# A change to a kernel

A Trainium2 kernel in raw Bass. Each change is traced through the code before it is run; then its result is given, and at the end why.

## The inputs

From the reference program:

~~~python
kernel_name = 'mk_xattn_ffn_d1_seqx_r8_d8a6bd'
~~~

The reference program's inputs, by name, type and shape:

~~~text
x: float32 [4, 512, 128]
ctx_1024: float32 [4, 154, 128]
mask_SxS2_ik0: int32 [512, 154]
L0_xattn_Wq: float32 [128, 128]
L0_xattn_bq: float32 [128]
L0_xattn_Wk: float32 [128, 128]
L0_xattn_bk: float32 [128]
L0_xattn_Wv: float32 [128, 128]
L0_xattn_bv: float32 [128]
L0_xattn_Wo: float32 [128, 128]
L0_xattn_bo: float32 [128]
L0_ffn_Wg: float32 [128, 16]
L0_ffn_W1: float32 [16, 128, 256]
L0_ffn_b1: float32 [16, 256]
L0_ffn_W11: float32 [16, 128, 256]
L0_ffn_b11: float32 [16, 256]
L0_ffn_W2: float32 [16, 256, 128]
L0_ffn_b2: float32 [16, 128]
L0_ffn_Ws1: float32 [128, 512]
L0_ffn_bs1: float32 [512]
L0_ffn_Ws11: float32 [128, 512]
L0_ffn_bs11: float32 [512]
L0_ffn_Ws2: float32 [512, 128]
L0_ffn_bs2: float32 [128]
~~~

## The kernel

This version passes the check below. Parts that the changes do not touch are left out, as marked.

~~~python
from contextlib import ExitStack
import concourse.bass as bass
from concourse import mybir
ALU = mybir.AluOpType
ACT = mybir.ActivationFunctionType
AX = mybir.AxisListType
F32 = mybir.dt.float32
F32R = mybir.dt.float32r
BF16 = mybir.dt.bfloat16
I32 = mybir.dt.int32
U32 = mybir.dt.uint32
P = 128
B, S, D = 4, 512, 128
# ... lines 14 to 16 left out
NG, HG = 4, 4
NE, H = 16, 256
NX = 18
NT = B * S // P
QT = S // P
TOK = B * S
EPS = 1e-5
MASKED = -float(2 ** 100)
BIG = 1e30
TILES = 2 * TOK // P + NE
SLOTS = TILES * P
XW = D + 2
TB = 8
NB = 3 * NE
C_ID = 0
C_MQ = 128
C_MK = 129
C_SELM = 130
C_SELO = 134
C_EPS = 138
C_DESC = 139
C_UP = 155
C_T128 = 283
C_LT = 299
C_TILE = 555
C_SPARE = C_TILE + TILES
C_DEST = C_SPARE + TILES
C_QUAD = C_DEST + 2 * NT
# ... lines 45 to 57 stand in the diff
        self.eng, self.sem, self.base, self.i, self.per, self.k = eng, sem, 0, 0, 0, 0
    def then(self, ins):
        self.k += 1
        ins.then_inc(self.sem, 1)
        self.eng.wait_ge(self.sem, self.i * self.per + (self.base + self.k))
    def enter(self, i, per, first):
# ... lines 64 to 67 left out
def reach(eng, sem, i, per, k):
    if isinstance(i, int) and i * per + k <= 0:
        return
    eng.wait_ge(sem, i * per + k)
def first_of(i):
    return isinstance(i, int) and i == 0
# ... lines 74 to 80 stand in the diff
            return stack.enter_context(nc.sbuf_tensor(name, shape, dt))
        def sem(name):
            return stack.enter_context(nc.semaphore(name))
        slot_dram = nc.dram_tensor("slot_rows", (SLOTS, XW), F32, kind="Internal").ap()
        result_dram = nc.dram_tensor("result_rows", (2 * TOK + SLOTS, D), F32, kind="Internal").ap()
        cst = sb("cst", [P, C_END])
        vec = sb("vec", [P, V_END])
        xs = sb("xs", [P, NT, D])
        x_hi, x_lo = sb("x_hi", [P, TOK], F32R), sb("x_lo", [P, TOK], F32R)
        bn, mv = sb("bn", [P, NT, 6]), sb("mv", [P, NT, 2])
        std, rstd, nmr = sb("std", [P, NT]), sb("rstd", [P, NT]), sb("nmr", [P, NT])
        xr = [sb("xr0", [P, NT, XW])]
        lg = sb("lg", [P, NT, NE])
        on_t = sb("on_t", [P, S])
        xn_b, lgt = on_t[:, :].rearrange("p (q d) -> p q d", q=QT), on_t[0:NE, :]
        zero = sb("zero", [P, XW])
# ... lines 97 to 106 stand in the diff
        mq_b, mk_b, mkl_b = sa("mq_b", [P, QT, SK], BF16), sa("mk_b", [P, S], BF16), sa("mkl_b", [32, S], BF16)
        wq_hi, wq_lo = sa("wq_hi", [P, NG * P], F32R), sa("wq_lo", [P, NG * P], F32R)
        wk_hi, wk_lo = sa("wk_hi", [P, NG * P], F32R), sa("wk_lo", [P, NG * P], F32R)
        wv_hi, wv_lo = sa("wv_hi", [P, D], F32R), sa("wv_lo", [P, D], F32R)
        mbq, mbk = sa("mbq", [P, NG]), sa("mbk", [P, NG])
        mpad = sa("mpad", [P, 2, QT, P])
        vx, vl = sa("vx", [P, NH, 32]), sa("vl", [P, NG, HG, 32])
        setup = ExitStack()
        def ss(name, shape, dt=F32):
            return setup.enter_context(nc.sbuf_tensor(name, shape, dt))
        wq_raw, wk_raw, wv_raw = ss("wq_raw", [P, NG * P]), ss("wk_raw", [P, NG * P]), ss("wv_raw", [P, D])
        mq_raw, mk_raw, mkl_raw = ss("mq_raw", [P, QT, SK], I32), ss("mk_raw", [P, S], I32), ss("mkl_raw", [32, S], I32)
        key_on = ss("key_on", [P, QT, SK])
        row_any, row_inv = ss("row_any", [P, QT]), ss("row_inv", [P, QT])
        setup.close()
        c_hi, c_lo = sa("c_hi", [P, CW], F32R), sa("c_lo", [P, CW], F32R)
        k_part, k_stack = sa("k_part", [P, 2, SKP], F32R), sa("k_stack", [P, 2, SKP])
        ks, ksl = sa("ks", [P, NH, SKP], F32R), sa("ksl", [P, NG, HG, 32], F32R)
        v_all = sa("v_all", [P, 2, D])
        q_part, qs = sa("q_part", [P, 2, S], F32R), sa("qs", [P, NG, S], F32R)
        tokens = ExitStack()
        xn = tokens.enter_context(nc.sbuf_tensor("xn", [P, NT, D], F32))
        tokens.close()
        pf = sa("pf", [P, RP, S])
        o_s = sa("o_s", [P, S])
# ... lines 132 to 138 stand in the diff
        sel = sb("sel", [P, NT, NE], BF16)
        count, tiles, first_tile, end_tile = (sb(n, [P, NE]) for n in ("count", "tiles", "first_tile", "end_tile"))
        scr, scr2 = sb("scr", [P, NE, NE]), sb("scr2", [P, NT, NE])
        slot_f, slot = sb("slot_f", [P, 2, NT]), sb("slot", [P, 2, NT], U32)
        te_f, te = sb("te_f", [1, TILES]), sb("te", [1, TILES], I32)
# ... lines 144 to 150 stand in the diff
        def sh(name, shape, dt=F32):
            return shared.enter_context(nc.sbuf_tensor(name, shape, dt))
# ... lines 153 to 168 stand in the diff
         k_part_done, k_stack_done, ks_done, ksl_done, v_mm, v_done, rinv_done, vx_done, vl_done, q_mm,
# ... lines 170 to 187 stand in the diff
        block = stack.enter_context(nc.Block())
        @block.sync
        def _(sp):
            sp.dma_start(xs[:, :, :], x).then_inc(ld_x, 16)
            sp.dma_start(cst[:, :], consts).then_inc(ld_c, 16)
            sp.dma_start(vec[:, :], bias_cols).then_inc(ld_c, 16)
            for dst, src in ((wk_raw, wk), (wv_raw, wv), (wq_raw, wq), (bor, bo_rows), (wg_s, wg), (wo_s, wo),
                             (bvr, bv_rows)):
                sp.dma_start(dst[:, :], src).then_inc(ld_w, 16)
            sp.dma_start(mq_raw[:, :, :], mask_q).then_inc(ld_m, 16)
            sp.dma_start(mk_raw[:, :], mask_k).then_inc(ld_m, 16)
# ... lines 199 to 225 stand in the diff
                for k in range(2):
                    rows = result_dram[k * TOK + c * S:k * TOK + c * S + S, :].rearrange("(t p) d -> p t d", p=P)
                    sp.dma_start(xr[k][:, QT * c:QT * c + QT, 0:D], rows).then_inc(ld_r[c], 16)
            for c in range(B):
                sp.wait_ge(out_done, c + 1)
                sp.dma_start(out[:, QT * c:QT * c + QT, :], xs[:, QT * c:QT * c + QT, :]).then_inc(stored, 16)
            sp.wait_ge(zeroed, 16)
            sp.wait_ge(stored, 16 * B)
        @block.vector
        def _(dve):
# ... lines 236 to 267 left out
            def batch_norm(b, nb):
# ... lines 269 to 271 left out
                dve.scalar_tensor_tensor(out=nmr[:, 0:QT], in0=mv[:, 0:QT, 0], scalar=-1.0, in1=rstd[:, 0:QT],
                                         op0=ALU.mult, op1=ALU.mult).then_inc(ln_step, 1)
# ... lines 274 to 279 left out
            def batch_low(b, nb):
                reach(dve, turned_hi, b, 1, nb + 1)
                tok = bass.ds((b + nb) * S, S)
                dve.tensor_tensor(x_lo[:, tok], ps[:, T_, :], x_hi[:, tok].bitcast(F32), ALU.subtract).then_inc(turned_lo, 1)
            def batch_logits(b, nb):
                reach(dve, lgt_turned, b, 1, nb + 1)
                dve.tensor_copy(lg[:, bass.ds((b + nb) * QT, QT), :],
                                ps[:, T_, 0:QT * NE].rearrange("p (t e) -> p t e", e=NE)).then_inc(lg_done, 1)
            def low_block(c):
                dve.wait_ge(xhi_done, c + 1)
                dve.tensor_tensor(x_lo[:, c * S:(c + 1) * S], ps[:, X_[c], :],
                                  x_hi[:, c * S:(c + 1) * S].bitcast(F32), ALU.subtract).then_inc(xlo_done, 1)
# ... lines 292 to 302 left out
            weights = ((wk_hi, wk_lo, wk_raw), (wv_hi, wv_lo, wv_raw), (wq_hi, wq_lo, wq_raw), (wg_hi, wg_lo, wg_s))
# ... lines 304 to 325 left out
            def add_bias(q):
                rows = xs[:, :, :].rearrange("p (b q) d -> p b q d", q=QT)[:, :, q, :]
# ... lines 328 to 330 left out
            def key_stack(b, m):
                reach(dve, k_part_done, b, 4, m + 1)
                reach(dve, ks_done, b, 16, 4 * m - 4)
                dve.scalar_tensor_tensor(out=k_stack[:, m % 2, :], in0=ps[:, Q_, 0:SKP],
                                         scalar=vec[:, V_BK + m % 4:V_BK + m % 4 + 1], in1=k_part[:, m % 2, :].bitcast(F32),
                                         op0=ALU.add, op1=ALU.subtract).then_inc(k_stack_done, 1)
            def q_stack(b, m):
                reach(dve, q_part_done, b, 4, m + 1)
                reach(dve, st_mm, b, 20, 5 * m + 5 - 20)
                dve.scalar_tensor_tensor(out=qs[:, m % 4, :], in0=ps[:, Q_, :],
                                         scalar=vec[:, V_BQ + m % 4:V_BQ + m % 4 + 1], in1=q_part[:, m % 2, :].bitcast(F32),
                                         op0=ALU.add, op1=ALU.subtract).then_inc(qs_done, 1)
# ... lines 343 to 348 left out
            def normalize(b, m):
# ... lines 350 to 355 left out
                dve.tensor_tensor(on[:, :, 32 * (m % 4):32 * (m % 4) + 32].rearrange("p q (j d) -> p q j d", d=DK),
                                  o[:, :, :, 0:DK], rinv[:, :, :].unsqueeze(3).to_broadcast([P, QT, HG, DK]),
                                  ALU.mult).then_inc(on_done, 1)
            def context_low(b, nb):
                reach(dve, ctx_hi_done, b, 1, nb + 1)
                dve.tensor_tensor(c_lo[:, :], ctx_s[:, bass.ds(b + nb, 1), :].rearrange("p a n -> p (a n)"),
                                  c_hi[:, :].bitcast(F32), ALU.subtract).then_inc(ctx_split, 1)
            def value_rows(b, nb):
# ... lines 364 to 366 left out
                dve.tensor_tensor(v_all[:, :, :], ps[:, M_, 0:2 * D].rearrange("p (a n) -> p a n", a=2),
                                  bvr[:, :].unsqueeze(1).to_broadcast([P, 2, D]), ALU.add).then_inc(v_done, 1)
            def add_attention(b, nb):
                reach(dve, x1_mm, b, 1, nb + 1)
                tiles = bass.ds((b + nb) * QT, QT)
                dve.tensor_tensor(xs[:, tiles, :], ps[:, T_, :].rearrange("p (q d) -> p q d", q=QT), xs[:, tiles, :],
                                  ALU.add).then_inc(x1_done, 1)
# ... lines 374 to 446 left out
            dve.tensor_tensor(m2[:, :], m2[:, :], m1[:, :], ALU.subtract).then_inc(ex_in, 1)
            dve.tensor_tensor(sel[:, :, :], one1[:, :, :], one2[:, :, :], ALU.add).then_inc(sel_done, 1)
# ... lines 449 to 475 left out
            def linear_half(k):
                u = k % 4
                dve.wait_ge(b_mm, k + 1)
                dve.wait_ge(silu_done, k + 1)
                reach(dve, hlo_done, 0, 0, k - 3)
                dve.scalar_tensor_tensor(out=f_h[:, k % 4, :], in0=ps[:, AB_ + 2 * (k % 2) + 1, :],
                                         scalar=vec[:, V_B11 + u:V_B11 + u + 1], in1=f_s[:, k % 2, :],
                                         op0=ALU.add, op1=ALU.mult).then_inc(h_done, 1)
            def h_low(k):
                dve.wait_ge(hhi_done, k + 1)
                reach(dve, w2_mm, 0, 0, k - 3)
                dve.tensor_tensor(h_lo[:, k % 4, :], f_h[:, k % 4, :], h_hi[:, k % 4, :].bitcast(F32),
                                  ALU.subtract).then_inc(hlo_done, 1)
            def add_shared(c):
                dve.wait_ge(ytt_mm, c + 1)
                rows = xs[:, QT * c:QT * c + QT, :]
                dve.tensor_tensor(rows, ps[:, c % 2, :].rearrange("p (q d) -> p q d", q=QT), rows,
                                  ALU.add).then_inc(x2_done, 1)
            def bias_step(k):
# ... lines 495 to 498 left out
                elif k == 1:
                    ins = dve.tensor_scalar(b_all[:, :], b_part[:, :], mask, None, ALU.mult)
                elif k in (4, 8):
                    ins = dve.tensor_scalar(b_sel[:, :], b_part[:, :], mask, None, ALU.mult)
                elif k in (5, 9):
                    ins = dve.tensor_tensor(b_all[:, :], b_all[:, :], b_sel[:, :], ALU.add)
                else:
                    ins = dve.tensor_tensor(b_raw[:, :], b_raw[:, :], b_part[:, :], ALU.subtract)
                ins.then_inc(b_step, 1)
            def tile_experts():
                link(dve.tensor_tensor(end_tile[:, :], first_tile[:, :], tiles[:, :], ALU.add))
                grid = [1, NE, NE]
                for c in range(0, TILES, NE):
# ... lines 512 to 518 stand in the diff
                tile_row = cst[0:NB, C_TILE:C_TILE + TILES]
                link(dve.tensor_scalar(from_row[:, :], tile_row, first_row[:, 0:1], None, ALU.is_ge))
                dve.scalar_tensor_tensor(out=tile_one[:, :], in0=tile_row, scalar=end_row[:, 0:1], in1=from_row[:, :],
                                         op0=ALU.is_lt, op1=ALU.mult).then_inc(tile_known, 1)
            dve.wait_ge(ld_b, 16)
            for k in range(16 + 10):
                if k < 16:
                    linear_half(k)
                if k < 10:
                    bias_step(k)
                if k == 12:
                    tile_experts()
                if 2 <= k < 18:
# ... lines 532 to 593 stand in the diff
                link(dve.tensor_tensor(rows, rows, xr[0][:, QT * c:QT * c + QT, 0:D], ALU.add))
                dve.tensor_tensor(rows, rows, xr[1][:, QT * c:QT * c + QT, 0:D], ALU.add).then_inc(out_done, 1)
        @block.gpsimd
        def _(pool):
            def key_stacks(b, m):
                reach(pool, k_stack_done, b, 4, m + 1)
                reach(pool, st_mm, b, 20, 5 * m + 5 - 20)
                apart(pool, pool_passed)
                for j in range(HG):
                    pool.tensor_scalar(ks[:, HG * (m % 4) + j, :], k_stack[:, m % 2, :],
                                       cst[:, C_SELM + j:C_SELM + j + 1],
                                       cst[:, C_SELO + j:C_SELO + j + 1], ALU.mult, ALU.add).then_inc(ks_done, 1)
                reach(pool, ks_done, b, 16, 4 * m + 4)
                apart(pool, pool_passed)
                pool.tensor_copy(ksl[:, m % 4, :, :],
                                 ks[:, HG * (m % 4):HG * (m % 4) + HG, P:SKP].bitcast(F32)).then_inc(ksl_done, 1)
            def values(b, m):
                reach(pool, v_done, b, 1, m // 4 + 1)
                reach(pool, pv_mm, b, 20, 5 * m + 5 - 20)
                apart(pool, pool_passed)
                cols = slice(32 * (m % 4), 32 * (m % 4) + 32)
                pool.tensor_copy(vx[:, HG * (m % 4):HG * (m % 4) + HG, 0:DK],
                                 v_all[:, 0, cols].rearrange("p (h d) -> p h d", d=DK)).then_inc(vx_done, 1)
                pool.tensor_tensor(vl[:, m % 4, :, 0:DK],
# ... lines 618 to 641 stand in the diff
            key_stacks(0, 1)
            values(0, 0)
            batch(0)
# ... lines 645 to 653 stand in the diff
                for k in range(2):
# ... lines 655 to 670 stand in the diff
                act.activation(std[:, 0:n], mv[:, 0:n, 1], ACT.Sqrt, bias=cst[:, C_EPS:C_EPS + 1]).then_inc(ln_std, 1)
            def batch_std(b, nb):
                reach(act, ln_var, b, 1, nb + 2)
                std_dev(QT)
            def batch_high(b, nb):
                reach(act, turned_mm, b, 1, nb + 1)
                apart(act, act_passed)
                act.activation(x_hi[:, bass.ds((b + nb) * S, S)], ps[:, T_, :], ACT.Copy)
                act.activation(xr[0][:, bass.ds((b + nb) * QT, QT), 0:D], xn_b[:, :, :], ACT.Copy).then_inc(turned_hi, 1)
            def batch_logits(b, nb):
                reach(act, lgt_mm, b, 1, nb + 1)
                act.activation(lgt[:, :], ps[0:NE, T_, :], ACT.Copy).then_inc(lgt_done, 1)
            def high_block(c):
                act.wait_ge(xt_done, c + 1)
                act.activation(x_hi[:, c * S:(c + 1) * S], ps[:, X_[c], :], ACT.Copy).then_inc(xhi_done, 1)
# ... lines 686 to 695 left out
            def k_hi(b, m):
                reach(act, k_mm, b, 4, m + 1)
                reach(act, k_stack_done, b, 4, m - 1)
                act.activation(k_part[:, m % 2, :], ps[:, Q_, 0:SKP], ACT.Identity, bias=mbk[:, m % 4:m % 4 + 1],
                               scale=cst[:, C_MK:C_MK + 1]).then_inc(k_part_done, 1)
            def q_hi(b, m):
                reach(act, q_mm, b, 4, m + 1)
                reach(act, qs_done, b, 4, m - 1)
                act.activation(q_part[:, m % 2, :], ps[:, Q_, :], ACT.Identity, bias=mbq[:, m % 4:m % 4 + 1],
                               scale=cst[:, C_MQ:C_MQ + 1]).then_inc(q_part_done, 1)
            def q_max_rows(b, m):
                reach(act, mt_mm, b, 4, m + 1)
                act.activation(qs[96:128, m % 4, :], ps[96:128, M_, :], ACT.Copy).then_inc(qmax_done, 1)
# ... lines 709 to 713 left out
            def context_high(b, nb):
# ... lines 715 to 717 left out
                act.activation(c_hi[:, :], ctx_s[:, bass.ds(b + nb, 1), :].rearrange("p a n -> p (a n)"),
                               ACT.Copy).then_inc(ctx_hi_done, 1)
            def outputs(b, g):
                reach(act, pv_mm, b, 20, 5 * g + 5)
                reach(act, ot_mm, b, 4, g)
                act.activation(o_s[:, :], ps[:, O_, :], ACT.Copy).then_inc(os_done, 1)
            def turned_outputs(b, nb):
                reach(act, ont_mm, b, 1, nb + 1)
                reach(act, x1_mm, b, 1, nb)
                act.activation(on_t[:, :], ps[:, T_, :], ACT.Copy).then_inc(ont_done, 1)
# ... lines 728 to 771 left out
            act.activation(xr[1][:, :, 0:D], xr[0][:, :, 0:D], ACT.Copy).then_inc(copied, 1)
            act.wait_ge(ex_in, 1)
            act.activation(ex[:, :], m2[:, :], ACT.Exp).then_inc(ex_done, 1)
            def silu(k):
# ... lines 776 to 778 left out
                act.activation(f_s[:, k % 2, :], ps[:, AB_ + 2 * (k % 2), :], ACT.Silu,
                               bias=vec[:, V_B1 + u:V_B1 + u + 1]).then_inc(silu_done, 1)
            def h_high(k):
                act.wait_ge(h_done, k + 1)
                reach(act, w2_mm, 0, 0, k - 3)
                act.activation(h_hi[:, k % 4, :], f_h[:, k % 4, :], ACT.Copy).then_inc(hhi_done, 1)
            def sums(c):
                act.wait_ge(w2_mm, 4 * c + 4)
                reach(act, ytt_mm, 0, 0, c)
                act.activation(yt[:, :], ps[:, c % 2, :], ACT.Identity, bias=vec[:, V_BS2:V_BS2 + 1]).then_inc(yt_done, 1)
            for k in range(16 + 8):
                if k < 16:
                    silu(k)
                if 2 <= k < 18:
# ... lines 793 to 826 stand in the diff
                pe.matmul(out_ap, w_hi_ap, m_hi_ap, start=start, stop=False)
                pe.matmul(out_ap, w_hi_ap, m_lo_ap, start=False, stop=False)
                return pe.matmul(out_ap, w_lo_ap, m_hi_ap, start=False, stop=stop)
            def turn_block(c):
                pe.wait_ge(xn_done, c + 1)
                for q in range(QT):
                    last = pe.transpose(ps[:, X_[c], P * q:P * q + P], xn[:, QT * c + q, :], ident)
# ... lines 834 to 836 left out
            def keys(b, m):
# ... lines 838 to 840 left out
                split_mm(ps[:, Q_, 0:SKP], wk_hi[:, w], wk_lo[:, w], c_hi[:, 0:SKP], c_lo[:, 0:SKP]).then_inc(k_mm, 1)
            def queries(b, m):
# ... lines 843 to 845 left out
                split_mm(ps[:, Q_, :], wq_hi[:, w], wq_lo[:, w], x_hi[:, tok], x_lo[:, tok]).then_inc(q_mm, 1)
# ... lines 847 to 914 left out
            def logits(b, nb):
# ... lines 916 to 919 left out
                split_mm(ps[0:NE, T_, :], wg_hi[:, :], wg_lo[:, :], x_hi[:, tok], x_lo[:, tok]).then_inc(lgt_mm, 1)
# ... lines 921 to 1006 left out
            def first(k):
# ... lines 1008 to 1010 left out
                for m, done in ((0, a_mm), (1, b_mm)):
                    cols = slice(H * m + P * u, H * m + P * u + P)
                    split_mm(ps[:, AB_ + 2 * (k % 2) + m, :], w[:, e, 0, cols], w[:, e, 1, cols], x_hi[:, tok],
                             x_lo[:, tok]).then_inc(done, 1)
            def second(k):
                pe.wait_ge(hlo_done, k + 1)
# ... lines 1017 to 1019 left out
                cols = slice(2 * H + P * (k % 2), 2 * H + P * (k % 2) + P)
                last = split_mm(ps[:, c % 2, :], w[:, e, 0, cols], w[:, e, 1, cols], h_hi[:, k % 4, :], h_lo[:, k % 4, :],
                                start=k % 4 == 0, stop=k % 4 == 3)
                last.then_inc(w2_mm, 1)
            def turn_sums(c):
                pe.wait_ge(yt_done, c + 1)
                for q in range(QT):
                    last = pe.transpose(ps[:, c % 2, P * q:P * q + P], yt[:, P * q:P * q + P], ident)
                last.then_inc(ytt_mm, 1)
            def rank_rows():
# ... lines 1030 to 1033 left out
                for t in range(NT - 1):
                    n = NT - 1 - t
                    last = pe.matmul(ps[:, RANK_, NE * (t + 1):NT * NE].rearrange("p (a e) -> p a e", e=NE), one_b[:, :],
                                     sel[:, t:t + 1, :].to_broadcast([P, n, NE]), start=False, stop=True,
# ... lines 1038 to 1042 left out
            rank_rows()
            for k in range(2, 16 + LAG + 2):
                if k < 16:
                    first(k)
                if LAG <= k < 16 + LAG:
                    second(k - LAG)
# ... lines 1049 to 1112 stand in the diff
    import numpy as np
    c = np.zeros((P, C_END), np.float32)
    p = np.arange(P)
    c[:, C_ID:C_ID + P] = np.eye(P)
    c[:, C_MQ] = p // 32 == 1
    c[:, C_MK] = p // 32 == 2
# ... lines 1119 to 1137 left out
def kernel(x, ctx_1024, mask_SxS2_ik0, L0_xattn_Wq, L0_xattn_bq, L0_xattn_Wk, L0_xattn_bk, L0_xattn_Wv, L0_xattn_bv,
# ... lines 1139 to 1143 left out
    def stacked(w):
        return np.tile(np.asarray(w).T.reshape(D, NG, 1, 32), (1, 1, 4, 1)).reshape(D, NG * P)
    def stacked_bias(v):
        return np.tile(np.asarray(v).reshape(NG, 1, 32), (1, 4, 1)).reshape(NG, P).T
    def halves(w):
        return np.stack([w[..., 0:H], w[..., H:2 * H]])
    ctx_t = np.zeros((D, B, CW), np.float32)
    c = np.asarray(ctx_1024).transpose(2, 0, 1)
    ctx_t[:, :, 0:SK] = c
    for j in range(HG):
        ctx_t[:, :, SKP + 32 * j:SKP + 32 * j + SK - P] = c[:, :, P:SK]
# ... lines 1155 to 1166 stand in the diff
        "wq": stacked(L0_xattn_Wq),
        "wk": stacked(L0_xattn_Wk),
        "wv": np.asarray(L0_xattn_Wv).T,
        "wo": np.asarray(L0_xattn_Wo).T,
        "mask_q": mask.reshape(QT, P, SK).transpose(1, 0, 2),
        "mask_k": mask.T[0:P],
        "mask_kl": mask_kl,
        "bias_cols": np.concatenate([stacked_bias(L0_xattn_bq), stacked_bias(L0_xattn_bk), b1, b11,
                                     np.asarray(L0_ffn_bs2)[:, None]], axis=1),
# ... lines 1176 to 1183 stand in the diff
    nc = bacc.Bacc("TRN2", target_bir_lowering=False, num_devices=1)
    aps = [nc.dram_tensor(name, a.shape, mybir.dt.from_np(a.dtype), kind="ExternalInput").ap()
           for name, a in arrays.items()]
    out = nc.dram_tensor("out", (P, NT, D), F32, kind="ExternalOutput").ap()
    build(nc, *aps, out)
    r = run_bass_kernel_spmd(nc, [arrays], core_ids=[0])
    return r.results[0]["out"].transpose(1, 0, 2).reshape(B, S, D)
~~~

## The check

Each version is built for the chip and then run in the instruction-level simulator with its race detector on. The run must end, and the outputs must be finite and agree with the reference within bounds. A version can fail by a data race, a semaphore race, a deadlock, NaN or inf, wrong values, a read of memory that it has not written, or a refusal by the build. The simulator fills memory that was never written with NaN and refuses most reads of bytes that still belong to an earlier tile.

## Change 1, to the kernel above

~~~diff
--- before.py
+++ after.py
@@ -45,13 +45,14 @@
 C_PART = C_QUAD + HG
 C_EXP = C_PART + 3
 C_END = C_EXP + NE
-V_BQ, V_BK, V_B1, V_B11, V_BS2 = 0, 4, 8, 44, 80
-V_END = 81
-NPRE = 14
+V_BQ, V_BK, V_B1, V_B11, V_BS2 = 0, 4, 8, 12, 16
+V_END = 17
 CW = SKP + P
-BW = 2 * H + D
 WE = 2 * H + 2 * D
+WU = 2 * H + 4
 RP = 5
+RW = 6
+RH = 3
 LAG = 4
 class Chain:
     def __init__(self, eng, sem):
@@ -74,7 +75,7 @@
 def apart(eng, passed):
     eng.sem_inc(passed, 1)
 def build(nc, x, ctx_t, wq, wk, wv, wo, mask_q, mask_k, mask_kl, bias_cols, bv_rows, bo_rows, wg, b_rows,
-          w_ffn, consts, out):
+          w_shared, w_up, w_down, consts, out):
     stack = ExitStack()
     with stack:
         def sb(name, shape, dt=F32):
@@ -97,10 +98,11 @@
         wg_s, wg_hi, wg_lo = sb("wg_s", [P, NE]), sb("wg_hi", [P, NE], F32R), sb("wg_lo", [P, NE], F32R)
         w_raw = sb("w_raw", [P, 2, WE])
         up_b, one_b = sb("up_b", [P, P], BF16), sb("one_b", [P, P], BF16)
+        w = sb("w", [P, 2, 2, WE], F32R)
+        wd = sb("wd", [P, NE, 2 * D])
         attention = ExitStack()
         def sa(name, shape, dt=F32):
             return attention.enter_context(nc.sbuf_tensor(name, shape, dt))
-        sa("weights_before", [P, NPRE, 2, WE])
         bor, row_nan = sa("bor", [P, D]), sa("row_nan", [P, QT])
         wo_s, bvr, ctx_s = sa("wo_s", [P, D]), sa("bvr", [P, D]), sa("ctx_s", [P, B, CW])
         identb, repb = sa("identb", [P, P], BF16), sa("repb", [32, HG, 32], BF16)
@@ -132,7 +134,6 @@
         rinv = sa("rinv", [P, QT, HG])
         on = sa("on", [P, QT, D])
         attention.close()
-        w = sb("w", [P, NX, 2, WE], F32R)
         xr.append(sb("xr1", [P, NT, XW]))
         top, one1, one2 = (sb(n, [P, NT, NE]) for n in ("top", "one1", "one2"))
         m1, m2, mi, g1, g2, ex = (sb(n, [P, NT]) for n in ("m1", "m2", "mi", "g1", "g2", "ex"))
@@ -144,7 +145,7 @@
         first_row, end_row, from_row = sb("first_row", [NB, 1]), sb("end_row", [NB, 1]), sb("from_row", [NB, TILES])
         tile_one = sb("tile_one", [NB, TILES], BF16)
         b_raw, b_part, b_all, b_sel = (
-            sb("b_raw", [NB, BW]), *(sb(n, [NB, BW], BF16) for n in ("b_part", "b_all", "b_sel")))
+            sb("b_raw", [NB, D]), *(sb(n, [NB, D], BF16) for n in ("b_part", "b_all", "b_sel")))
         xg = sb("xg", [P, 2, 4, XW])
         yt = on_t
         shared = ExitStack()
@@ -153,16 +154,16 @@
         f_s, f_h = sh("f_s", [P, 2, S]), sh("f_h", [P, 4, S])
         h_hi, h_lo = sh("h_hi", [P, 4, S], F32R), sh("h_lo", [P, 4, S], F32R)
         shared.close()
-        xg_hi, xg_lo = sb("xg_hi", [P, 2, 4 * P], F32R), sb("xg_lo", [P, 2, 4 * P], F32R)
+        wu = sb("wu", [P, RW, WU])
+        x_t = sb("x_t", [P, 2, 4 * P])
         gate, dest = sb("gate", [P, TB]), sb("dest", [P, TB], U32)
-        e_s, e_h = sb("e_s", [P, 2, H]), sb("e_h", [P, 2, H])
-        e_hi, e_lo = sb("e_hi", [P, 2, H], F32R), sb("e_lo", [P, 2, H], F32R)
-        half, yo = sb("half", [P, 2, D]), sb("yo", [P, 4, D])
+        e_s, e_h = sb("e_s", [P, 2, H]), sb("e_h", [P, RH, H])
+        yo = sb("yo", [P, 4, D])
         ps = stack.enter_context(nc.psum_tensor("ps", [P, 8, 512], F32))
         Q_, M_, KS_, ST_, O_, T_ = 0, 1, 2, 4, 6, 7
         X_ = (0, 4, 5, 6)
         CNT_, RANK_, AB_ = 2, 3, 4
-        TX_, E_, TH_, Y_ = 0, 2, 4, 6
+        TX_, A_, B_, Y_ = 0, 2, 4, 6
         (ld_x, ld_c, ld_w, ld_m, ld_ctx, ld_b, zeroed, dve_step, pool_passed, act_passed, dve_passed, pe_passed,
          cleared, consts_done, whi_done, ln_var, ln_std, ln_step, normed, turned_mm, turned_hi, turned_lo, lgt_mm, lgt_done,
          lgt_turned, xn_done, xt_done, xhi_done, xlo_done, ctx_hi_done, ctx_split, k_mm,
@@ -170,18 +171,19 @@
          q_part_done, qs_done, smax_mm, max_done, mt_mm, qmax_done, st_mm, exp_done, pv_mm, os_done, ot_mm,
          on_done, ont_mm, ont_done, x1_mm, x1_done, w_split, b_step, lg_done, ex_in, ex_done, copied, sel_done,
          rank_mm, slots_done, sent, tile_known, a_mm, b_mm, silu_done, h_done, hhi_done, hlo_done, w2_mm, yt_done,
-         ytt_mm, x2_done, tx_mm, xghi_done, xglo_done, meta_done, e_mm, esilu_done, eh_done, th_mm, ehi_done,
-         elo_done, ey_mm, half_done, yo_done, out_done, stored) = (sem(n) for n in (
+         ytt_mm, x2_done, tx_mm, xgt_done, meta_done, gate_mm, lin_mm, esilu_done, eh_done,
+         ey_mm, yo_done, out_done, stored, ld_d) = (sem(n) for n in (
             "ld_x ld_c ld_w ld_m ld_ctx ld_b zeroed dve_step pool_passed act_passed dve_passed pe_passed cleared "
             "consts_done whi_done ln_var ln_std ln_step normed turned_mm turned_hi turned_lo lgt_mm lgt_done "
             "lgt_turned xn_done xt_done xhi_done xlo_done ctx_hi_done ctx_split k_mm k_part_done "
             "k_stack_done ks_done ksl_done v_mm v_done rinv_done vx_done vl_done q_mm q_part_done qs_done smax_mm "
             "max_done mt_mm qmax_done st_mm exp_done pv_mm os_done ot_mm on_done ont_mm ont_done x1_mm x1_done "
             "w_split b_step lg_done ex_in ex_done copied sel_done rank_mm slots_done sent tile_known a_mm b_mm "
-            "silu_done h_done hhi_done hlo_done w2_mm yt_done ytt_mm x2_done tx_mm xghi_done xglo_done meta_done "
-            "e_mm esilu_done eh_done th_mm ehi_done elo_done ey_mm half_done yo_done out_done stored").split())
+            "silu_done h_done hhi_done hlo_done w2_mm yt_done ytt_mm x2_done tx_mm xgt_done meta_done "
+            "gate_mm lin_mm esilu_done eh_done ey_mm yo_done out_done stored ld_d").split())
         ld_f = [sem(f"ld_f{par}") for par in range(2)]
         ld_g = [sem(f"ld_g{par}") for par in range(2)]
+        ld_u = [sem(f"ld_u{r}") for r in range(RW)]
         ld_r = [sem(f"ld_r{c}") for c in range(B)]
         returned = [sem(f"returned{r}") for r in range(4)]
         ident = cst[:, C_ID:C_ID + P]
@@ -199,27 +201,34 @@
             sp.dma_start(mkl_raw[:, :], mask_kl).then_inc(ld_m, 16)
             sp.dma_start(ctx_s[:, :, :], ctx_t).then_inc(ld_ctx, 16)
             for e in range(2):
-                sp.dma_start(w_raw[:, e, :], w_ffn[e, :, :]).then_inc(ld_f[e], 16)
+                sp.dma_start(w_raw[:, e, :], w_shared[e, :, :]).then_inc(ld_f[e], 16)
             sp.wait_ge(cleared, 1)
             sp.dma_start(slot_dram.rearrange("(p s) n -> p s n", p=P),
                          zero[:, :].unsqueeze(1).to_broadcast([P, TILES, XW])).then_inc(zeroed, 16)
-            with sp.Fori(1, NX // 2) as i:
-                for par in range(2):
-                    sp.wait_ge(w_split, i * 4 + (2 * par - 2))
-                    sp.dma_start(w_raw[:, par, :],
-                                 w_ffn[bass.ds(i * 2 + par, 1), :, :].rearrange("a p n -> (a p) n")).then_inc(ld_f[par], 16)
-            sp.wait_ge(x1_done, B)
             sp.dma_start(b_raw[:, :], b_rows).then_inc(ld_b, 16)
+            sp.dma_start(wd[:, :, :], w_down.rearrange("e p n -> p e n")).then_inc(ld_d, 16)
             rows = slot_dram.rearrange("(g j p) n -> g p j n", p=P, j=4)
+            def load_rows(g):
+                if g >= 2:
+                    sp.wait_ge(tx_mm, g - 1)
+                    sp.wait_ge(meta_done, g - 1)
+                sp.dma_start(xg[:, g % 2, :, :], rows[g]).then_inc(ld_g[g % 2], 16)
+            def load_weights(n):
+                e = sp.value_load(te[0:1, n:n + 1], min_val=0, max_val=NE - 1)
+                if n >= RW:
+                    sp.wait_ge(eh_done, 2 * (n - RW + 1))
+                sp.dma_start(wu[:, n % RW, :], w_up[bass.ds(e, 1), :, :].rearrange("a p n -> (a p) n")
+                             ).then_inc(ld_u[n % RW], 16)
+            sp.wait_ge(tile_known, 1)
+            for n in range(RW):
+                load_weights(n)
             sp.wait_ge(sent, 2 * NT * 16)
-            for par in range(2):
-                sp.dma_start(xg[:, par, :, :], rows[par]).then_inc(ld_g[par], 16)
-            with sp.Fori(1, TILES // TB) as i:
-                for par in range(2):
-                    sp.wait_ge(tx_mm, i * 2 + (par - 1))
-                    sp.wait_ge(meta_done, i * 2 + (par - 1))
-                    sp.dma_start(xg[:, par, :, :], rows[bass.ds(i * 2 + par, 1), :, :, :].rearrange("g p j n -> (g p) j n")
-                                 ).then_inc(ld_g[par], 16)
+            for g in range(2):
+                load_rows(g)
+            for n in range(RW, TILES):
+                if n % 4 == 2 and n // 4 + 1 < TILES // 4:
+                    load_rows(n // 4 + 1)
+                load_weights(n)
             for r in range(4):
                 sp.wait_ge(returned[r], TILES // 4 * 16)
             for c in range(B):
@@ -512,7 +521,7 @@
                     link(dve.tensor_tensor(scr[0:1, :, :], cst[0:1, C_TILE + c:C_TILE + c + NE].unsqueeze(2).to_broadcast(grid),
                                            end_tile[0:1, :].unsqueeze(1).to_broadcast(grid), ALU.is_ge))
                     link(dve.tensor_reduce(te_f[:, c:c + NE], scr[0:1, :, :], AX.X, ALU.add))
-                dve.tensor_scalar(te[:, :], te_f[:, :], float(NE - 1), float(NX - NE), ALU.min, ALU.add)
+                dve.tensor_scalar(te[:, :], te_f[:, :], float(NE - 1), None, ALU.min)
                 for of, row_ in ((first_tile, first_row), (end_tile, end_row)):
                     link(dve.tensor_tensor(scr2[0:NB, 0, :], of[0:NB, :], cst[0:NB, C_EXP:C_EXP + NE], ALU.mult))
                     link(dve.tensor_reduce(row_[:, :], scr2[0:NB, 0, :], AX.X, ALU.add))
@@ -532,62 +541,42 @@
                     h_low(k - 2)
                 if k >= 10 and (k - 10) % 4 == 0 and (k - 10) // 4 < B:
                     add_shared((k - 10) // 4)
-            def meta(i, g):
-                reach(dve, ld_g[g], i, 16, 16)
-                dve.tensor_copy(gate[:, 4 * g:4 * g + 4].unsqueeze(2), xg[:, g, :, D:D + 1])
-                dve.tensor_tensor(dest[:, 4 * g:4 * g + 4].unsqueeze(2), xg[:, g, :, D + 1:D + 2],
-                                  cst[:, bass.ds(i * TB + (C_SPARE + 4 * g), 4)].unsqueeze(2),
+            def meta(g):
+                dve.wait_ge(ld_g[g % 2], 16 * (g // 2) + 16)
+                if g >= 2:
+                    dve.wait_ge(yo_done, 4 * g - 4)
+                    for r in range(4):
+                        dve.wait_ge(returned[r], 16 * (g - 1))
+                cols = slice(4 * (g % 2), 4 * (g % 2) + 4)
+                dve.tensor_copy(gate[:, cols].unsqueeze(2), xg[:, g % 2, :, D:D + 1])
+                dve.tensor_tensor(dest[:, cols].unsqueeze(2), xg[:, g % 2, :, D + 1:D + 2],
+                                  cst[:, C_SPARE + 4 * g:C_SPARE + 4 * g + 4].unsqueeze(2),
                                   ALU.add).then_inc(meta_done, 1)
-            def x_low(i, g):
-                reach(dve, xghi_done, i, 2, g + 1)
-                reach(dve, e_mm, i, TB, 4 * g - 4)
-                dve.tensor_tensor(xg_lo[:, g % 2, :], ps[:, TX_ + g % 2, :], xg_hi[:, g % 2, :].bitcast(F32),
-                                  ALU.subtract).then_inc(xglo_done, 1)
-            def hidden(i, k):
-                reach(dve, esilu_done, i, TB, k + 1)
-                reach(dve, th_mm, i, TB, k - 1)
-                dve.tensor_tensor(e_h[:, k % 2, :], ps[:, E_ + k % 2, H:2 * H], e_s[:, k % 2, :],
-                                  ALU.mult).then_inc(eh_done, 1)
-            def hidden_low(i, k):
-                reach(dve, ehi_done, i, TB, k + 1)
-                reach(dve, ey_mm, i, TB, k - 1)
-                dve.tensor_tensor(e_lo[:, k % 2, :], ps[:, TH_ + k % 2, 0:H], e_hi[:, k % 2, :].bitcast(F32),
-                                  ALU.subtract).then_inc(elo_done, 1)
-            def result_half(i, k):
-                reach(dve, ey_mm, i, TB, k + 1)
-                reach(dve, meta_done, i, 2, k // 4 + 1)
-                dve.tensor_scalar(half[:, k % 2, :], ps[:, Y_ + k % 2, D:2 * D], gate[:, k % TB:k % TB + 1], None,
-                                  ALU.mult).then_inc(half_done, 1)
-            def result(i, k):
-                reach(dve, half_done, i, TB, k + 1)
-                reach(dve, returned[k % 4], i, 32, 16 * (k // 4))
-                dve.scalar_tensor_tensor(out=yo[:, k % 4, :], in0=ps[:, Y_ + k % 2, 0:D], scalar=gate[:, k % TB:k % TB + 1],
-                                         in1=half[:, k % 2, :], op0=ALU.mult, op1=ALU.add).then_inc(yo_done, 1)
-            def tiles_of(i, last=False):
-                for k in range(TB):
-                    hidden(i, k)
-                    if k >= 2 or not first_of(i):
-                        result_half(i, k - 2)
-                    if k >= 1 or not first_of(i):
-                        hidden_low(i, k - 1)
-                    if k == 2:
-                        x_low(i, 1)
-                    if k == 6 and not last:
-                        x_low(i, 2)
-                    if k >= 2 or not first_of(i):
-                        result(i, k - 2)
-                    if k % 4 == 1:
-                        meta(i, k // 4)
-            x_low(0, 0)
-            tiles_of(0)
-            with dve.Fori(1, TILES // TB - 1) as i:
-                tiles_of(i)
-            i = TILES // TB - 1
-            tiles_of(i, last=True)
-            hidden_low(i, TB - 1)
-            for k in (TB - 2, TB - 1):
-                result_half(i, k)
-                result(i, k)
+            def hidden(n):
+                dve.wait_ge(lin_mm, n + 1)
+                if n >= RH:
+                    dve.wait_ge(ey_mm, n - RH + 1)
+                for c in range(2):
+                    dve.wait_ge(esilu_done, 2 * n + c + 1)
+                    cols = slice(P * c, P * c + P)
+                    dve.scalar_tensor_tensor(out=e_h[:, n % RH, cols], in0=ps[:, B_ + n % 2, cols],
+                                             scalar=wu[:, n % RW, 2 * H + 2 + c:2 * H + 3 + c], in1=e_s[:, n % 2, cols],
+                                             op0=ALU.add, op1=ALU.mult).then_inc(eh_done, 1)
+            def result(n):
+                dve.wait_ge(ey_mm, n + 1)
+                dve.wait_ge(meta_done, n // 4 + 1)
+                if n >= 4:
+                    dve.wait_ge(returned[n % 4], 16 * (n // 4))
+                dve.tensor_scalar(yo[:, n % 4, :], ps[:, Y_ + n % 2, 0:D], gate[:, n % TB:n % TB + 1], None,
+                                  ALU.mult).then_inc(yo_done, 1)
+            meta(0)
+            for n in range(TILES + 2):
+                if n < TILES:
+                    hidden(n)
+                if n >= 2:
+                    result(n - 2)
+                if n % 4 == 2 and n // 4 + 1 < TILES // 4:
+                    meta(n // 4 + 1)
             for c in range(B):
                 dve.wait_ge(ld_r[c], 32)
                 rows = xs[:, QT * c:QT * c + QT, :]
@@ -618,24 +607,19 @@
                                    v_all[:, 1, cols].rearrange("p (j d) -> p j d", d=DK),
                                    cst[:, C_QUAD:C_QUAD + HG].unsqueeze(2).to_broadcast([P, HG, DK]),
                                    ALU.mult).then_inc(vl_done, 1)
-            def split_weights(b, k):
-                reach(pool, ld_f[k % 2], b, 32, 16 * (k // 2) + 16)
-                apart(pool, pool_passed)
-                hi, lo = (w[:, bass.ds(b * 4 + k, 1), part, :].rearrange("p a n -> p (a n)") for part in range(2))
-                pool.tensor_copy(hi, w_raw[:, k % 2, :]).then_inc(w_split, 1)
-                reach(pool, w_split, b, 8, 2 * k + 1)
-                apart(pool, pool_passed)
-                pool.tensor_tensor(lo, w_raw[:, k % 2, :], hi.bitcast(F32), ALU.subtract).then_inc(w_split, 1)
+            def split_weights(e):
+                pool.wait_ge(ld_f[e], 16)
+                pool.tensor_copy(w[:, e, 0, :], w_raw[:, e, :]).then_inc(w_split, 1)
+                pool.wait_ge(w_split, 2 * e + 1)
+                pool.tensor_tensor(w[:, e, 1, :], w_raw[:, e, :], w[:, e, 0, :].bitcast(F32), ALU.subtract).then_inc(w_split, 1)
             def batch(b, last=False):
                 for g in range(NG):
                     if not last or g + 2 < NG:
                         key_stacks(b, g + 2)
                     if not last or g + 1 < NG:
                         values(b, g + 1)
-                    if not last:
-                        split_weights(b, g + 2)
-            split_weights(0, 0)
-            split_weights(0, 1)
+            split_weights(0)
+            split_weights(1)
             pool.wait_ge(cleared, 1)
             pool.wait_ge(ld_c, 32)
             key_stacks(0, 0)
@@ -645,9 +629,6 @@
             with pool.Fori(1, B - 1) as b:
                 batch(b)
             batch(B - 1, last=True)
-            pool.wait_ge(x1_done, B)
-            for k in range(2, 6):
-                split_weights(3, k)
             pool.wait_ge(zeroed, 16)
             pool.wait_ge(slots_done, 1)
             for t in range(NT):
@@ -655,16 +636,11 @@
                     pool.indirect_dma_start(out=slot_dram[:, :],
                                             out_offset=bass.IndirectOffsetOnAxis(ap=slot[:, k, t:t + 1], axis=0),
                                             in_=xr[k][:, t, :], in_offset=None).then_inc(sent, 16)
-            def send(i):
-                for k in range(TB):
-                    reach(pool, yo_done, i, TB, k + 1)
-                    apart(pool, pool_passed)
-                    pool.indirect_dma_start(out=result_dram[:, :],
-                                            out_offset=bass.IndirectOffsetOnAxis(ap=dest[:, k:k + 1], axis=0),
-                                            in_=yo[:, k % 4, :], in_offset=None).then_inc(returned[k % 4], 16)
-            send(0)
-            with pool.Fori(1, TILES // TB) as i:
-                send(i)
+            for n in range(TILES):
+                pool.wait_ge(yo_done, n + 1)
+                pool.indirect_dma_start(out=result_dram[:, :],
+                                        out_offset=bass.IndirectOffsetOnAxis(ap=dest[:, n % TB:n % TB + 1], axis=0),
+                                        in_=yo[:, n % 4, :], in_offset=None).then_inc(returned[n % 4], 16)
         @block.scalar
         def _(act):
             def std_dev(n):
@@ -793,34 +769,24 @@
                     h_high(k - 2)
                 if k >= 8 and k % 4 == 0 and k // 4 - 2 < B:
                     sums(k // 4 - 2)
-            def x_group(i, g):
-                reach(act, tx_mm, i, 2, g + 1)
-                reach(act, e_mm, i, TB, 4 * g - 4)
-                act.activation(xg_hi[:, g % 2, :], ps[:, TX_ + g % 2, :], ACT.Copy).then_inc(xghi_done, 1)
-            def silu_tile(i, k):
-                reach(act, e_mm, i, TB, k + 1)
-                reach(act, eh_done, i, TB, k - 1)
-                act.activation(e_s[:, k % 2, :], ps[:, E_ + k % 2, 0:H], ACT.Silu).then_inc(esilu_done, 1)
-            def hidden_high(i, k):
-                reach(act, th_mm, i, TB, k + 1)
-                reach(act, ey_mm, i, TB, k - 1)
-                act.activation(e_hi[:, k % 2, :], ps[:, TH_ + k % 2, 0:H], ACT.Copy).then_inc(ehi_done, 1)
-            def tiles_of(i, last=False):
-                for k in range(TB):
-                    silu_tile(i, k)
-                    if k >= 1 or not first_of(i):
-                        hidden_high(i, k - 1)
-                    if k == 2:
-                        x_group(i, 1)
-                    if k == 6 and not last:
-                        x_group(i, 2)
-            x_group(0, 0)
-            tiles_of(0)
-            with act.Fori(1, TILES // TB - 1) as i:
-                tiles_of(i)
-            i = TILES // TB - 1
-            tiles_of(i, last=True)
-            hidden_high(i, TB - 1)
+            def x_group(g):
+                act.wait_ge(tx_mm, g + 1)
+                if g >= 2:
+                    act.wait_ge(lin_mm, 4 * (g - 1))
+                act.activation(x_t[:, g % 2, :], ps[:, TX_ + g % 2, :], ACT.Copy).then_inc(xgt_done, 1)
+            def silu_tile(n):
+                act.wait_ge(gate_mm, n + 1)
+                for c in range(2):
+                    if n >= 2:
+                        act.wait_ge(eh_done, 2 * (n - 2) + c + 1)
+                    cols = slice(P * c, P * c + P)
+                    act.activation(e_s[:, n % 2, cols], ps[:, A_ + n % 2, cols], ACT.Silu,
+                                   bias=wu[:, n % RW, 2 * H + c:2 * H + c + 1]).then_inc(esilu_done, 1)
+            x_group(0)
+            for n in range(TILES):
+                silu_tile(n)
+                if n % 4 == 1 and n // 4 + 1 < TILES // 4:
+                    x_group(n // 4 + 1)
         @block.tensor
         def _(pe):
             def split_mm(out_ap, w_hi_ap, w_lo_ap, m_hi_ap, m_lo_ap, start=True, stop=True):
@@ -1049,64 +1015,58 @@
                 if 9 <= k < 21 and k % 4 == 1:
                     turn_sums((k - 9) // 4)
             def expert_of(n):
-                return pe.value_load(te[0:1, n:n + 1], min_val=NX - NE, max_val=NX - 1)
-            def tile_biases(n, out_ap, cols, start):
-                pe.matmul(out_ap, tile_one[:, n:n + 1].to_broadcast([NB, P]), b_all[:, cols], start=start, stop=False)
-            def weights(e, part, cols):
-                return w[:, bass.ds(e, 1), part, cols].rearrange("p a n -> p (a n)")
+                return pe.value_load(te[0:1, n:n + 1], min_val=0, max_val=NE - 1)
             def turn_rows(g):
                 pe.wait_ge(ld_g[g % 2], 16 + 16 * (g // 2))
                 if g == 1:
                     pe.wait_ge(x2_done, B)
-                reach(pe, xglo_done, 0, 0, g - 1)
+                if g >= 2:
+                    pe.wait_ge(xgt_done, g - 1)
                 for j in range(4):
                     last = pe.transpose(ps[:, TX_ + g % 2, P * j:P * j + P], xg[:, g % 2, j, 0:D], ident)
                 last.then_inc(tx_mm, 1)
-            def up(n, e):
+            def up(n):
                 g = n // 4
-                pe.wait_ge(xglo_done, g + 1)
-                reach(pe, eh_done, 0, 0, n - 1)
-                o = ps[:, E_ + n % 2, :]
-                tile_biases(n, o, slice(0, 2 * H), start=True)
-                hi, lo = (v[:, g % 2, P * (n % 4):P * (n % 4) + P] for v in (xg_hi, xg_lo))
-                split_mm(o, hi, lo, weights(e, 0, slice(0, 2 * H)), weights(e, 1, slice(0, 2 * H)),
-                         start=False).then_inc(e_mm, 1)
-            def turn_hidden(n):
-                pe.wait_ge(eh_done, n + 1)
-                reach(pe, elo_done, 0, 0, n - 1)
+                pe.wait_ge(ld_u[n % RW], 16 * (n // RW) + 16)
+                pe.wait_ge(xgt_done, g + 1)
+                rows = x_t[:, g % 2, P * (n % 4):P * (n % 4) + P]
+                if n >= 2:
+                    pe.wait_ge(esilu_done, 2 * (n - 1))
                 for c in range(2):
-                    last = pe.transpose(ps[:, TH_ + n % 2, P * c:P * c + P], e_h[:, n % 2, P * c:P * c + P], ident)
-                last.then_inc(th_mm, 1)
+                    last = pe.matmul(ps[:, A_ + n % 2, P * c:P * c + P], wu[:, n % RW, P * c:P * c + P], rows,
+                                     start=True, stop=True)
+                last.then_inc(gate_mm, 1)
+                if n >= 2:
+                    pe.wait_ge(eh_done, 2 * (n - 1))
+                for c in range(2):
+                    last = pe.matmul(ps[:, B_ + n % 2, P * c:P * c + P], wu[:, n % RW, H + P * c:H + P * c + P], rows,
+                                     start=True, stop=True)
+                last.then_inc(lin_mm, 1)
             def down(n, e):
-                pe.wait_ge(elo_done, n + 1)
-                reach(pe, yo_done, 0, 0, n - 1)
-                both, o = ps[:, Y_ + n % 2, 0:2 * D], ps[:, Y_ + n % 2, 0:D]
-                (hi0, lo0), (hi1, lo1) = ([v[:, n % 2, P * c:P * c + P] for v in (e_hi, e_lo)] for c in range(2))
-                c0, c1 = (slice(2 * H + D * c, 2 * H + D * c + D) for c in range(2))
-                def parts(cols):
-                    return w[:, bass.ds(e, 1), :, cols].rearrange("p a s n -> p (a s) n")
-                pe.matmul(both.rearrange("p (s n) -> p s n", s=2), hi0, parts(c0), start=True, stop=False)
-                tile_biases(n, o, slice(2 * H, BW), start=False)
-                pe.matmul(o, lo0, weights(e, 0, c0), start=False, stop=False)
-                pe.matmul(o, lo1, weights(e, 0, c1), start=False, stop=False)
-                last = pe.matmul(both.rearrange("p (s n) -> p s n", s=2), hi1, parts(c1), start=False, stop=True)
+                pe.wait_ge(eh_done, 2 * n + 2)
+                if n >= 2:
+                    pe.wait_ge(yo_done, n - 1)
+                o = ps[:, Y_ + n % 2, 0:D]
+                pe.matmul(o, tile_one[:, n:n + 1].to_broadcast([NB, P]), b_all[:, :], start=True, stop=False)
+                for c in range(2):
+                    last = pe.matmul(o, e_h[:, n % RH, P * c:P * c + P],
+                                     wd[:, bass.ds(e, 1), D * c:D * c + D].rearrange("p a n -> p (a n)"),
+                                     start=False, stop=c == 1)
                 last.then_inc(ey_mm, 1)
             pe.wait_ge(x2_done, B - 1)
             turn_rows(0)
             turn_sums(B - 1)
             pe.wait_ge(tile_known, 1)
-            pe.wait_ge(w_split, 2 * NX)
+            pe.wait_ge(ld_d, 16)
             pe.wait_ge(b_step, 10)
             experts = {0: expert_of(0)}
             for n in range(TILES + 2):
                 if n % 4 == 1 and n // 4 + 1 < TILES // 4:
                     turn_rows(n // 4 + 1)
                 if n < TILES:
-                    up(n, experts[n])
-                if n + 1 < TILES:
-                    experts[n + 1] = expert_of(n + 1)
-                if 1 <= n <= TILES:
-                    turn_hidden(n - 1)
+                    up(n)
+                if 1 <= n < TILES:
+                    experts[n] = expert_of(n)
                 if n >= 2:
                     down(n - 2, experts.pop(n - 2))
 def constants():
@@ -1155,12 +1115,11 @@
     mask = np.asarray(mask_SxS2_ik0)
     mask_kl = np.zeros((32, S), mask.dtype)
     mask_kl[0:SK - P] = mask.T[P:SK]
-    w1 = np.concatenate([halves(L0_ffn_Ws1), L0_ffn_W1])
-    w11 = np.concatenate([halves(L0_ffn_Ws11), L0_ffn_W11])
-    w2 = np.concatenate([np.asarray(L0_ffn_Ws2).reshape(2, H, D), L0_ffn_W2])
-    w2 = w2.reshape(NX, 2, P, D).transpose(0, 2, 1, 3).reshape(NX, P, 2 * D)
-    b1 = np.concatenate([halves(L0_ffn_bs1), L0_ffn_b1]).reshape(NX * 2, P).T
-    b11 = np.concatenate([halves(L0_ffn_bs11), L0_ffn_b11]).reshape(NX * 2, P).T
+    w1, w11 = halves(L0_ffn_Ws1), halves(L0_ffn_Ws11)
+    def chunks(w):
+        return np.asarray(w).reshape(-1, 2, P, D).transpose(0, 2, 1, 3).reshape(-1, P, 2 * D)
+    b1, b11 = (halves(v).reshape(4, P).T for v in (L0_ffn_bs1, L0_ffn_bs11))
+    biases = np.concatenate([np.asarray(v).reshape(NE, 2, P) for v in (L0_ffn_b1, L0_ffn_b11)], axis=1).transpose(0, 2, 1)
     arrays = {
         "x": np.asarray(x).reshape(NT, P, D).transpose(1, 0, 2),
         "ctx_t": ctx_t,
@@ -1176,8 +1135,10 @@
         "bv_rows": np.tile(np.asarray(L0_xattn_bv), (P, 1)),
         "bo_rows": np.tile(np.asarray(L0_xattn_bo), (P, 1)),
         "wg": L0_ffn_Wg,
-        "b_rows": np.tile(np.concatenate([L0_ffn_b1, L0_ffn_b11, L0_ffn_b2], axis=1), (3, 1)),
-        "w_ffn": np.concatenate([w1, w11, w2], axis=2),
+        "b_rows": np.tile(np.asarray(L0_ffn_b2), (3, 1)),
+        "w_shared": np.concatenate([w1, w11, chunks(L0_ffn_Ws2)], axis=2),
+        "w_up": np.concatenate([L0_ffn_W1, L0_ffn_W11, biases], axis=2),
+        "w_down": chunks(L0_ffn_W2),
         "consts": constants(),
     }
     arrays = {name: np.ascontiguousarray(a) for name, a in arrays.items()}
~~~

### Trace

1. The diff, hunk by hunk.
   - Constants: bias columns shrink, `NPRE` and `BW` go, and `WU = 516`, `RW = 6`, `RH = 3` arrive.
   - `build` takes `w_shared, w_up, w_down`.
   - SBUF: `w` shrinks to `[P, 2, 2, WE]` and moves ahead of `attention`, as does new `wd`. `weights_before` goes. `b_raw` shrinks to `[NB, D]`. `wu` and `x_t` follow `shared.close()`.
   - PSUM names become `TX_, A_, B_, Y_ = 0, 2, 4, 6`. Semaphores are renamed, with new `ld_u[6]` and `ld_d`.
   - sync: the `Fori` weight loop and `sp.wait_ge(x1_done, B)` go. `b_raw` and `wd` load early, and `wu` loads per tile through `te`.
   - vector: `te` loses its offset; `meta`, `hidden` and `result` are rewritten.
   - gpsimd: two weight splits, and an unrolled send.
   - scalar: `x_group` and `silu_tile`. tensor: `up` and `down`.
   - Host: packing of the weights and biases.

2. Space. The old `w` took 18*2*768*4 = 110592 bytes. The new buffers take `w` 12288, `wd` 16*256*4 = 16384 and `wu` 6*516*4 = 12384 bytes. The total falls, so no space refusal follows.

3. `w` and `wd` stand before `attention = ExitStack()`, so the attention buffers do not share their bytes. The early `wd` DMA is clear of attention, and `pe.wait_ge(ld_d, 16)` precedes its reads. The early load of `wd` closes.

4. The early load of `b_raw`. The lines now run: `sp.wait_ge(cleared, 1)`, the zeroing DMA, then `sp.dma_start(b_raw[:, :], b_rows).then_inc(ld_b, 16)`. The removed block held `sp.wait_ge(x1_done, B)`, which kept the load until attention ended. Does `b_raw` have bytes of its own? It is allocated by `sb` after `attention.close()`, so it reuses the attention region.
   Offsets from the start of that region, after it: `xr1` 16*130*4 = 8320; three of 1024 give 11392; six of 64 give 11776; `sel` 512 gives 12288; four of 64 give 12544; `scr` and `scr2` give 14592; slots 256 give 14848; `te_f` and `te` 192 each (TILES = 64*... see step 5).

5. TILES corrected: 2*2048//128 + 16 = 48, so 192 bytes each, giving 15232. Two 4-byte columns, `from_row` 192 and `tile_one` 96 give about 15530. `b_raw` is about 15530 to 16040, plus any padding.
   Attention side: `bor` 512, `row_nan` 16, `wo_s` and `bvr` give 1552. `SK` and `SKP` are in lines left out; the 32-row `mkl` buffers and `SK - P` suggest SKP near 160, making `ctx_s` about 4608 (6160). `identb` and `repb` give 6672, the masks about 3200 more, and `wq_hi`, `wq_lo`, `wk_hi`, `wk_lo` are 2048 each, running from about 9900 to 18100. So `b_raw` falls in or beside `wk_hi`. A moderate change in SK only shifts it among these projection weights.

6. Is that buffer still live when the DMA is issued? `keys(b, m)` reads `wk_hi[:, w]` and `wk_lo[:, w]` in every batch, and `queries` reads `wq_hi` and `wq_lo`. The pool waits `cleared` before its first `key_stacks(0, 0)`, so `cleared` comes before attention and does not show that it is over. The sync queue has no other wait before the load. The Trainium skill, in its overview, says engines are parallel and unsynchronized accesses to one memory are a real hazard. Nothing orders this write with the split that fills these weights or the matmuls that read them. This is a data race on partitions 0 to 47.

7. The new `wu` loads. `wu` is the first `sb` after `shared.close()`, so it starts where `f_s` started: `f_s` 2*512*4 = 4096, `f_h` 8192, then `h_hi`. With 12384 bytes `wu` covers all of `f_s` and `f_h` and 96 bytes of `h_hi`. SP does `sp.wait_ge(tile_known, 1)` and at once loads slots 0 to 5. Is the shared FFN over then? `tile_known` is raised in `tile_experts()` at `if k == 12`, after `linear_half(12)`. Trips k = 13, 14 and 15 still write `f_h`, ACT's `silu` still writes `f_s`, and `h_low(k - 2)` runs to k = 17 on `f_h`. The wait on `sent` comes only after these six loads. No line orders them behind the FFN: a second data race.

8. The row loads. `xg` sits before `shared`, and its first two loads wait `sent`; later ones wait `tx_mm` and `meta_done` at g - 1. For g = 2: one turn and one meta done, so slot 0 is free. Closed.

9. `wu` ring: n = 6 waits `eh_done` 2. The second chunk of `hidden(0)` follows `lin_mm` 1 and both silus, so matmul and bias readers of slot 0 are done. For n = 47 the wait is 84, which is tile 41's last chunk in the same slot 5. Closed.

10. PSUM: `up(n)` waits `esilu_done` 2(n - 1) for A bank 2 + n % 2, and `eh_done` 2(n - 1) for B bank 4 + n % 2. At n = 2 both need 2, tile 0's two chunks. The second chunk's start clears bits only, and each chunk is one closed matmul, so no accumulation is lost. `down` uses one start per Y bank, with `yo_done` n - 1 guarding reuse. Closed.

11. `e_h`: `hidden(3)` waits `ey_mm` 1, freeing slot 0. `meta(2)` waits `yo_done` 4 and `returned` 16 for all four slots, so gate and dest of group 0 are read out. The pool's sends increment in the same order as `yo` slots, and `result(4)` waits `returned[0]` 16. No cycle appears: meta(2) runs at n = 6, after result(4), which needs only tile 0 to 4 sends. Closed.

12. Experts: `te` now holds 0 to 15, matching `w_up` and `w_down`; biases give two gate columns then two linear ones, matching 2H + c and 2H + 2 + c. Values would be right were the memory whole.

13. Forecast. The `b_raw` load in step 6 is met first and occurs on every schedule, since its only gate comes before attention. The `wu` loads of step 7 would be a second unordered overlap. Wrong values would also result, but the race detector should report the unordered accesses. A data race is expected.

Verdict before the run: it fails with a data race (chance of passing: 3 in 100).

### Result

The version failed with a data race.

~~~text
RaceCondition: Single-core race (core 0)
WRITE(wk_hi) without proper synchronization with prior op WRITE(b_raw) that updates ld_b to 16, but this WRITE only waited on ld_b >= 0. The prior op is SDMA packets on HWDGE queue of SP (qSPDynamicHW) engines 0,1,2,3,4,5,6,7,8,9,10,11,12,13,14,15 (#17 on engine 0).
Prior Instruction I-70 :  SP DMACopy out=[dt.float32@b_raw_set:[[128, 48], [1, 128]]] in=[dt.float32@b_rows_set:[[128, 48], [1, 128]]] queue=qSPDynamicHW mode=Copy oob_is_err=True cce_op=AluOpType.bypass single_packet=False ant_dge_precooked=True  update:S[ld_b]+=16
Current Instruction I-2833 : ACT Activation wait:S[ld_w]>=112 out=[dt.float32r@wk_hi_set:[[512, 128], [1, 512]]] in=[dt.float32@wk_raw_set:[[512, 128], [1, 512]], 0, 1, 0] func=ActivationFunctionType.Copy 
~~~

## Trying a fix

Step 6 found it: `b_raw`, loaded by I-70 with `ld_b` 16, shares bytes with `wk_hi`, written by I-2833. The removed `x1_done` wait must precede that load, not `wd`. Step 7's six `wu` loads likewise need `w2_mm` 16, after the shared FFN's last readers.

~~~diff
--- before.py
+++ after.py
@@ -206,6 +206,7 @@
             sp.dma_start(slot_dram.rearrange("(p s) n -> p s n", p=P),
                          zero[:, :].unsqueeze(1).to_broadcast([P, TILES, XW])).then_inc(zeroed, 16)
+            sp.dma_start(wd[:, :, :], w_down.rearrange("e p n -> p e n")).then_inc(ld_d, 16)
+            sp.wait_ge(x1_done, B)
             sp.dma_start(b_raw[:, :], b_rows).then_inc(ld_b, 16)
-            sp.dma_start(wd[:, :, :], w_down.rearrange("e p n -> p e n")).then_inc(ld_d, 16)
             rows = slot_dram.rearrange("(g j p) n -> g p j n", p=P, j=4)
             def load_rows(g):
@@ -221,4 +222,5 @@
                              ).then_inc(ld_u[n % RW], 16)
             sp.wait_ge(tile_known, 1)
+            sp.wait_ge(w2_mm, 16)
             for n in range(RW):
                 load_weights(n)
~~~

`x1_done` at B closes the attention readers below `b_raw`. `w2_mm` at 16 follows `hlo_done` 16, hence every `h_done`, `hhi_done` and `silu_done`, and the last read of `h_hi`. Neither wait needs a later SP load, so no cycle appears, and no space total changes. The risk left is an overlap in lines left out, since post-attention buffers now lie over other attention bytes, or a fault in the tile loop that the race hid. A pass is likely. Chance of passing: 82 in 100.

The patched version passed the check.

The run confirms that both overlaps are ordered in the patched version, which was not run on a chip. The patch cures them. The `w2_mm` wait was not tested alone, so the run does not prove it needed. Given up are the load of `b_raw` during attention and the first six `wu` loads during the shared FFN. "must precede that load" is too strong: bytes of its own for `b_raw`, outside attention, would also do.

## Why change 1 failed

The deciding rule is the check's: a DMA's access and an engine's access to the same bytes, at least one of them a write, need an order, and here the bytes are shared because the code closes `attention` before it allocates `b_raw`. The Trainium skill's DMA page says that DMA engines do not wait on semaphores: the issuing sequencer waits before it dispatches the DMA. So only a wait that stands before the load in the sync queue can hold it back. Before the change the `x1_done` wait protected the load of `b_raw`.

A chip would be harmed: landing after the split, the load spoils key weights that later matmuls read; landing before it, its bias rows are overwritten before the DVE reads them.

The trace in hindsight. Steps 4 to 6 decided it. Step 5 rests on a guess, "suggest SKP near 160", for lines left out; the message settles the buffer by naming `wk_hi`.

Step 11 is false in "which needs only tile 0 to 4 sends": `result(4)` waits `returned[0]` at 16, the send of tile 0 alone. Its closing stands, since `meta(2)` needs sends 0 to 3, and those depend only on results already issued.

Step 7's second race recounts correctly: 4096 + 8192 + 96 = 12384, and `tile_known` does not show that the shared FFN is over when the first six `wu` loads start. The message does not report it, and no run tested it alone. The patched version orders those loads with `w2_mm` at 16.

To carry over. When a load is moved ahead of a wait, find where its destination is allocated: if it reuses bytes of a closed `ExitStack`, check that some remaining wait still orders the load behind every access to the earlier buffers.
